# A change to a kernel

A Trainium2 kernel in raw Bass. Each change is traced through the code before it is run; then its result is given, and at the end why.

## The inputs

From the reference program:

~~~python
kernel_name = 'mk_decoder_postln_d2_seqx_r8_660d67'
~~~

The reference program's inputs, by name, type and shape:

~~~text
x: float32 [4, 256, 256]
ctx_512: float32 [4, 256, 64]
L0_attn_Wq: float32 [256, 256]
L0_attn_Wk: float32 [64, 256]
L0_attn_Wv: float32 [64, 256]
L0_attn_memory: float32 [64, 64]
L0_attn_memory_norm: float32 [64, 1]
L0_attn_memory_weight: float32 [1]
L0_xattn_Wq: float32 [64, 64]
L0_xattn_Wk: float32 [64, 64]
L0_xattn_gamma_raw: float32 []
L0_ffn_w_gate: float32 [256, 8]
L0_ffn_wi_0: float32 [8, 256, 128]
L0_ffn_wi_1: float32 [8, 256, 128]
L0_ffn_wo: float32 [8, 128, 256]
L1_attn_rms1_w: float32 [256]
L1_attn_rms2_w: float32 [256]
L1_attn_Wq: float32 [256, 1536]
L1_attn_Wk: float32 [256, 1536]
L1_attn_Wv: float32 [256, 3072]
L1_attn_Wa: float32 [256, 32]
L1_attn_Wb: float32 [256, 32]
L1_attn_Wg: float32 [256, 3072]
L1_attn_dt_bias: float32 [32]
L1_attn_A_log: float32 [32]
L1_attn_conv_q_w: float32 [1536, 4]
L1_attn_conv_k_w: float32 [1536, 4]
L1_attn_conv_v_w: float32 [3072, 4]
L1_attn_gnorm_w: float32 [96]
L1_attn_Wo: float32 [3072, 256]
L1_attn_W1: float32 [256, 704]
L1_attn_W3: float32 [256, 704]
L1_attn_W2: float32 [704, 256]
L1_xattn_Wq: float32 [256, 256]
L1_xattn_Wkv_expand: float32 [512, 64]
L1_xattn_Wout: float32 [256, 256]
L1_ffn_router_w: float32 [8, 256]
L1_ffn_shared_gate: float32 [176, 256]
L1_ffn_shared_up: float32 [176, 256]
L1_ffn_shared_down: float32 [256, 176]
L1_ffn_w_gate: float32 [8, 176, 256]
L1_ffn_w_up: float32 [8, 176, 256]
L1_ffn_w_down: float32 [8, 256, 176]
~~~

## The kernel

This version passes the check below. Parts that the changes do not touch are left out, as marked.

~~~python
import numpy as np
import concourse.bass as bass
from concourse import mybir
from contextlib import ExitStack
F32 = mybir.dt.float32
BF16 = mybir.dt.bfloat16
ALU = mybir.AluOpType
ACT = mybir.ActivationFunctionType
AX = mybir.AxisListType
P = 128
B, S, D = 4, 256, 256
N = B * S
# ... lines 13 to 17 left out
class Steps:
    def __init__(self, eng, sem, passed):
        self.eng, self.sem, self.passed, self.base, self.k = eng, sem, passed, 0, 0
    def done(self, ins):
        ins.then_inc(self.sem, 1)
        self.k += 1
    def wait(self, alone=False):
# ... lines 25 to 28 left out
        self.before, self.per = self.base + self.k, per
# ... lines 30 to 33 left out
def build(nc, A, out, stages=6, start=0):
    ctx = ExitStack()
    with ctx:
# ... lines 37 to 43 left out
        def wk(name, shape, dt=F32):
            n = int(np.prod(shape[1:]))
            words = -(-n // (2 if dt == BF16 else 1))
            words += words % 2
            ap = arena[0:shape[0], arena_at[0]:arena_at[0] + words]
            arena_at[0] += words
            assert arena_at[0] <= ARENA, (name, arena_at[0])
            ap = (ap.bitcast(BF16) if dt == BF16 else ap)[:, 0:n]
            dims = " ".join(f"d{i}" for i in range(1, len(shape)))
            return ap.rearrange(f"p ({dims}) -> p {dims}", **{f"d{i}": shape[i] for i in range(1, len(shape))})
        bank = [ctx.enter_context(nc.psum_tensor(f"bank{i}", [P, 512], F32)) for i in range(8)]
# ... lines 55 to 246 left out
        def attn0_act(act):
            act.wait_ge(a0_loaded, 16 * 9)
            act.activation(a0_w[:, 1:2], a0_w[:, 0:1], ACT.Exp, scale=-1.0).then_inc(a0_exp, 1)
# ... lines 250 to 255 left out
            act.activation(a0_elu[:, :, :], a0_neg[:, :, :], ACT.Exp).then_inc(a0_exp, 1)
# ... lines 257 to 294 left out
        def attn0_dve(dve):
# ... lines 296 to 312 left out
            for i in range(NT):
# ... lines 314 to 319 left out
                dve.tensor_tensor(res[:, t:t + 2, :].rearrange("p t (g two n) -> p t g two n", two=2, n=DKV)[:, :, :, odd, :],
                                  dots[:, :, :, 0:DKV],
                                  a0_den[:, i, :].rearrange("p (t g) -> p t g", t=2).unsqueeze(3)
                                  .to_broadcast([P, 2, NQ // 2, DKV]), ALU.mult).then_inc(a0_mem_read, 1)
# ... lines 324 to 410 left out
        def xattn0_act(act):
# ... lines 412 to 415 left out
            with act.Fori(0, B) as b:
# ... lines 417 to 421 left out
                act.activation(x1_sig[:, :, :].rearrange("p a n -> p (a n)"), bank[1][:, :], ACT.Sigmoid,
                               scale=X1_SCALE).then_inc(x1_sim_ready, 1)
        def xattn0_dve(dve):
# ... lines 425 to 429 left out
            with dve.Fori(0, B) as b:
# ... lines 431 to 433 left out
                for r in range(ROUNDS):
# ... lines 435 to 438 left out
                    st_.wait(alone=True)
                    if r < ROUNDS - 1:
# ... lines 441 to 443 left out
                        st_.wait(alone=True)
# ... lines 445 to 498 left out
        def weights_dve(dve, time, chosen_only):
# ... lines 500 to 509 left out
            st.done(dve.tensor_tensor(rt_w[:, :, :], rt_w[:, :, :],
                                      rt_one[:, :].unsqueeze(2).to_broadcast([P, NT, E]), ALU.mult))
            st.wait()
        def exp_logits_act(act, time):
            act.wait_ge(rt_shifted, time)
            act.activation(rt_exp[:, :, :], rt_exp[:, :, :], ACT.Exp).then_inc(rt_exp_ready, 1)
# ... lines 516 to 519 left out
        m2_wo = [sb(f"m2_wo{i}", [DFF, D]) for i in range(2)]
# ... lines 521 to 533 left out
        def moe0_stream(sp):
            with sp.Fori(0, E // 2) as e2:
                for i in range(2):
                    e = e2 * 2 + i
                    sp.wait_ge(m2_down, e * 4 + 4)
                    for dst, name in ((m2_wi[0][i], "m2_wi0"), (m2_wi[1][i], "m2_wi1")):
                        sp.dma_start(dst[:, :, :].unsqueeze(1),
                                     A[name].rearrange("e (c p) n -> p e c n", p=P)[:, bass.ds(e, 1), :, :])\
                            .then_inc(m2_w[i], 16)
                    sp.dma_start(m2_wo[i][:, :].unsqueeze(1),
                                 A["m2_wo"].rearrange("e p n -> p e n")[:, bass.ds(e, 1), :]).then_inc(m2_w[i], 16)
        def moe0_pe(pe):
# ... lines 546 to 553 left out
            with pe.Fori(0, E // 2) as e2:
                for i in range(2):
# ... lines 556 to 564 left out
                    def down(half):
                        pe.wait_ge(m2_hidden, e * 2 + half + 3)
                        for pair in range(2):
                            pe.wait_ge(m2_added, e * 4 + half * 2 + pair + 1)
                            for j in range(2):
                                ins = pe.matmul(bank[4 + 2 * half + pair][:, j * D:(j + 1) * D],
# ... lines 571 to 585 left out
        def moe0_dve(dve):
# ... lines 587 to 597 left out
            with dve.Fori(0, E) as e:
# ... lines 599 to 603 left out
                for q in range(4):
                    dve.wait_ge(m2_added, e * 4 + q + 1)
                    dve.wait_ge(m2_down, e * 4 + q + 9)
                    for j in range(2):
                        t = 2 * q + j
                        ins = dve.scalar_tensor_tensor(res[:, t, :], bank[4 + q][:, j * D:(j + 1) * D],
# ... lines 610 to 613 left out
        H, DK, DV = 32, 48, 96
        HG = 4
        NG = H // HG
        KP = 64
# ... lines 618 to 621 left out
        U = ST * HG
        BLK = 32
        FF, FC = 704, 8
        FP = FF // FC
        g3_wk = sb("g3_wk", [P, DC, HG, KP])
        g3_wq = sb("g3_wq", [P, DC, HG, KP])
        g3_wv = sb("g3_wv", [P, DC, GV])
        g3_wg = sb("g3_wg", [P, DC, GV])
        g3_wo = sb("g3_wo", [P, VC, D])
# ... lines 631 to 639 left out
        minus_pairs = sb("minus_pairs", [P, BLK])
        ident_blk = sb("ident_blk", [P, BLK])
        quadrant = sb("quadrant", [P, 4, BLK])
        y_mask = sb("y_mask", [P, 4, BLK // 2])
        h_T = x_T
        g3_ms = wk("g3_ms", [P, NT])
        g3_sqx = wk("g3_sqx", [P, D])
# ... lines 647 to 650 left out
        hb = wk("hb", [P, DC, S])
        tb = wk("tb", [P, 4, ST, HG])
# ... lines 653 to 657 left out
        kS, qS = (wk(n, [P, 2, S]) for n in ("kS", "qS"))
        kM = wk("kM", [P, HG, S])
        vS = wk("vS", [P, VC, S])
        gM = wk("gM", [P, ST, HG, P])
        Dx = wk("Dx", [P, ST, HG, P])
        Dm = gM
        Am = wk("Am", [P, U, P])
        Pm = wk("Pm", [P, ST, HG, P])
        PT = wk("PT", [P, ST, HG, P])
        sq = wk("sq", [P, ST, 2 * HG, KP])
        ss = wk("ss", [P, ST, 2 * HG])
        rn = wk("rn", [P, ST, 2 * HG])
        rb = wk("rb", [P, ST, HG])
# ... lines 671 to 676 stand in the diff
        R = wk("R", [P, ST, HG, DV])
        KSs = wk("KSs", [P, HG, DV])
        T_c, TT_c = (wk(n, [P, U, BLK]) for n in ("T_c", "TT_c"))
        Yc = wk("Yc", [P, U, BLK // 2])
        Y2 = wk("Y2", [P, U, BLK])
        T64 = wk("T64", [64, U, 64])
        Y3 = wk("Y3", [64, U, 64])
        TTf = wk("TTf", [P, U, P])
# ... lines 685 to 688 left out
        ms = wk("ms", [P, U])
# ... lines 690 to 697 left out
        f3_w2 = wk("f3_w2", [FP, FC, D])
        f3_act = [wk(f"f3_act{i}", [FP, 512]) for i in range(2)]
        f3_hid = wk("f3_hid", [FP, FC, N])
        h_tok = wk("h_tok", [P, NT, D])
        g3_wo_arrived, g3_wo_good, g3_loaded, g3_w, g3_zero, g3_masks, pe_passed = (
            sem(n) for n in ("g3_wo_arrived", "g3_wo_good", "g3_loaded", "g3_w", "g3_zero", "g3_masks", "pe_passed"))
        g3_cleared = sem("g3_cleared")
        rms_sum, rms_ms, rms_root, rms_tok, rms_blocks, rms_T = (
            sem(n) for n in ("rms_sum", "rms_ms", "rms_root", "rms_tok", "rms_blocks", "rms_T"))
# ... lines 707 to 717 stand in the diff
        AHEAD = LOOP_SEMS["dve_front"].split()
        L, nth = {}, {}
        for group, members in LOOP_SEMS.items():
            group_sem = sem("l_" + group)
            for n, name in enumerate(members.split()):
                L[name], nth[name] = group_sem, (n + 1, len(members.split()))
# ... lines 724 to 729 left out
        def rms_act(act, time, src):
# ... lines 731 to 739 left out
            for half in range(2):
                for c in range(DC):
                    n += 1
                    act.wait_ge(rms_blocks, 4 * time + n)
                    act.activation(h_T[:, c, half * 512:(half + 1) * 512], bank[4 + 2 * c + half][:, :], ACT.Copy,
                                   scale=g3_rms[:, time, c:c + 1]).then_inc(rms_T, 1)
        def rms_dve(dve, time, src):
            st = chains["dve"]
            dve.wait_ge(rms_sum, NT * (time + 1))
            dve.tensor_scalar(g3_ms[:, :], g3_ms[:, :], 1.0 / D, 1e-5, ALU.mult, ALU.add).then_inc(rms_ms, 1)
# ... lines 750 to 765 left out
        def gdn_sync(sp):
# ... lines 767 to 774 left out
            for i, name in enumerate(("g3_ck", "g3_cq")):
                for hh in range(2):
                    loads.append((g3_ck[KP * hh:KP * hh + DK, i, :, :],
                                  A[name].rearrange("(m a d) k -> a d m k", a=2, d=DK)[hh]))
# ... lines 779 to 782 left out
        def gdn_stream(sp):
# ... lines 784 to 791 left out
            def load_wo(hg):
                sp.dma_start(g3_wo[:, :, :].unsqueeze(1),
# ... lines 794 to 816 left out
        def gdn_pe(pe):
# ... lines 818 to 831 left out
            def step(it, hg, front, back, outp):
                def ready(name, alone=False):
                    pe.wait_ge(L[name], after(name, it))
                    if alone:
                        pe.sem_inc(pe_passed, 1)
                def project(name, w, dst):
                    for m in range(2):
                        for c in range(DC):
                            ins = pe.matmul(dst[:, m * S:(m + 1) * S],
                                            w[:, c, 2 * m:2 * m + 2, :].rearrange("p h d -> p (h d)"), hb[:, c, :],
                                            start=(c == 0), stop=(c == DC - 1))
                    ins.then_inc(L[name], 1)
                def project_v(parts):
                    for m in parts:
                        for c in range(DC):
                            ins = pe.matmul(bank[6 + m // 2][:, (m % 2) * S:(m % 2 + 1) * S],
                                            g3_wv[:, c, m * P:(m + 1) * P], hb[:, c, :],
                                            start=(c == 0), stop=(c == DC - 1))
                    if m == VC - 1:
                        ins.then_inc(L["proj_v"], 1)
                def gate(st):
                    for c in range(DC):
                        ins = pe.matmul(bank[4 + st][:, 0:GV], hb[:, c, st * P:(st + 1) * P], g3_wg[:, c, :],
# ... lines 855 to 857 left out
                def level_y(n):
                    s = LEVELS[n]
                    if n:
                        pe.wait_ge(L["lev_t"], it * 4 + n)
                        pe.sem_inc(pe_passed, 1)
                    for u in range(U):
                        for q in range(4):
                            r = slice(BLK * q, BLK * q + BLK)
                            ins = pe.matmul(bank[0][r, u * 16:(u + 1) * 16].rearrange("p (b s) -> p b s", s=s),
                                            Am[r, u, BLK * q:BLK * q + BLK],
                                            TT_c[r, u, :].rearrange("p (b two s) -> p b two s", two=2, s=s)[:, :, 1, :],
                                            start=True, stop=True)
                    ins.then_inc(L["lev_y"], 1)
                def level_z(n):
                    pe.wait_ge(L["lev_ym"], it * 4 + n + 1)
                    pe.sem_inc(pe_passed, 1)
                    for u in range(U):
                        for q in range(4):
                            r = slice(BLK * q, BLK * q + BLK)
                            ins = pe.matmul(bank[1][r, u * 16:(u + 1) * 16], T_c[r, u, :], Yc[r, u, :],
                                            start=True, stop=True)
                    ins.then_inc(L["lev_z"], 1)
                def transpose_P(st):
                    for h in range(HG):
                        ins = pe.transpose(bank[2 + st][:, h * P:(h + 1) * P], Pm[:, st, h, :], ident[:, :])
                    if st:
                        ins.then_inc(L["PTb"], 1)
# ... lines 885 to 898 stand in the diff
                    for st in range(ST):
                        ins = pe.matmul(bank[6 + st][:, :], upto[:, :], gM[:, st, :, :].rearrange("p h n -> p (h n)"),
                                        start=True, stop=True)
                    ins.then_inc(L["L"], 1)
                def tok_kq():
                    ready("q_s")
                    for st in range(ST):
                        for i, src in enumerate((kS, qS)):
# ... lines 907 to 909 left out
                    ins.then_inc(L["tok_kq"], 1)
                def outputs_T():
                    if back:
# ... lines 913 to 919 left out
                if front:
                    pe.wait_ge(g3_w, (hg + 1) * 16 * 6)
                    pe.wait_ge(L["Pm"], before("Pm", it))
                    ready("hb")
                    project("proj_k", g3_wk, bank[4])
                    project("proj_q", g3_wq, bank[5])
                pe.wait_ge(L["handed"], it + 1)
                pe.sem_inc(pe_passed, 1)
                if back:
                    level_y(0)
                if front:
                    project_v((0, 1))
                if back:
                    level_z(0)
                if front:
                    project_v((2,))
                    ready("x_q")
                    gate(0)
                if back:
                    level_y(1)
                if front:
                    gate(1)
                if back:
                    transpose_P(0)
                    transpose_P(1)
                    level_z(1)
                if front:
                    exponents()
                if back:
                    level_y(2)
                if front:
# ... lines 951 to 964 stand in the diff
                    for st in range(ST):
                        for m in range(VC):
                            ins = pe.matmul(bank[3][:, st * D:(st + 1) * D], oT[:, st, m, :], g3_wo[:, m, :],
# ... lines 968 to 984 stand in the diff
                            e = slice(64 * q, 64 * q + BLK)
                            ins = pe.matmul(bank[1][e, u * BLK:(u + 1) * BLK], T_c[e, u, :], Y2[e, u, :],
                                            start=True, stop=True)
                    ins.then_inc(L["z2"], 1)
                if back:
                    if outp:
                        ready("oT", alone=True)
                    for u in range(U):
# ... lines 993 to 1010 stand in the diff
                                        start=True, stop=True)
# ... lines 1012 to 1019 stand in the diff
                    ready("d0s")
                    for h in range(HG):
# ... lines 1022 to 1029 stand in the diff
                        for m in range(2):
                            ins = pe.matmul(bank[i][:, 2 * m * DV:(2 * m + 2) * DV], kq2[:, i, m, :],
# ... lines 1032 to 1041 stand in the diff
                        ins = pe.matmul(bank[2][:, h * DV:(h + 1) * DV], TTf[:, HG + h, :], R[:, 1, h, :],
                                        start=True, stop=True)
                    ins.then_inc(L["d1"], 1)
                    for st in range(ST):
                        if st:
                            ready("d1s")
                        for h in range(HG):
# ... lines 1049 to 1067 left out
            for t in range(NT):
                for ic in range(FC):
                    ins = pe.matmul(bank[4 + t // 2][:, (t % 2) * D:(t % 2 + 1) * D], f3_hid[:, ic, t * P:(t + 1) * P],
# ... lines 1071 to 1073 left out
        def gdn_act(act):
            act.wait_ge(g3_loaded, 16 * 12)
            rms_act(act, 0, x_tok)
            act.activation(g3_bias[:, 1, :], g3_bias[:, 1, :], ACT.Exp).then_inc(t3_exp, 1)
            act.wait_ge(t3_ab, 1)
            ab = bank[0][:, :].rearrange("p (t n) -> p t n", t=NT)
            act.activation(tabs[:, 1, :, :], ab[:, :, H:], ACT.Exp, scale=-1.0).then_inc(t3_exp, 1)
            act.wait_ge(t3_neg, 1)
            act.activation(g3_t2[:, :, :], g3_t2[:, :, :], ACT.Exp).then_inc(t3_exp, 1)
            act.wait_ge(t3_one, 1)
            act.activation(g3_t2[:, :, :], g3_t2[:, :, :], ACT.Ln).then_inc(t3_ln, 1)
            act.wait_ge(t3_G, 1)
            act.activation(tabs[:, 2:4, :, :].rearrange("p i t h -> p (i t h)"), bank[1][:, :], ACT.Exp)\
                .then_inc(t3_done, 1)
            def step(it, front, back, outp):
                def ready(name):
                    act.wait_ge(L[name], after(name, it))
                def project(name, src, x, y, m0, n):
                    ready("proj_" + name)
                    for m in range(n):
                        p = bank[src + m // 2][:, (m % 2) * S:(m % 2 + 1) * S]
                        act.activation(x[:, m, PAD:], p, ACT.Copy)
                        ins = act.activation(y[:, m, :], p, ACT.Copy, scale=cwb[:, m0 + m, CS - 1:CS])
                    ins.then_inc(L["x_" + name], 1)
                if front:
                    ready("small")
# ... lines 1100 to 1103 left out
                if front:
                    project("q", 5, xq, yq, 2, 2)
                if outp:
                    ready("ms")
                    act.activation(ms[:, :], ms[:, :], ACT.Ln).then_inc(L["msl"], 1)
                    ready("msl")
                    act.activation(ms[:, :], ms[:, :], ACT.Exp, scale=-0.5).then_inc(L["rs"], 1)
                if front:
                    project("v", 6, xv, yv, 4, 3)
                    ready("y_k")
                    act.activation(kS[:, :, :], yk[:, :, :], ACT.Silu)
                    for hh in range(2):
                        r = slice(KP * hh, KP * hh + DK)
                        ins = act.activation(kM[r, hh::2, :], yk[r, :, :], ACT.Silu)
                    ins.then_inc(L["k_s"], 1)
# ... lines 1119 to 1122 left out
                    ins.then_inc(L["gate_s"], 1)
                if back:
# ... lines 1125 to 1128 left out
                if front:
                    ready("y_q")
                    act.activation(qS[:, :, :], yq[:, :, :], ACT.Silu).then_inc(L["q_s"], 1)
                    ready("y_v")
                    act.activation(vS[:, :, :], yv[:, :, :], ACT.Silu).then_inc(L["v_s"], 1)
                    ready("L")
                    for st in range(ST):
                        ins = act.activation(Dx[:, st, :, :].rearrange("p h n -> p (h n)"), bank[6 + st][:, :], ACT.Exp)
                    ins.then_inc(L["D"], 1)
                    ready("tok_kq")
                    for st in range(ST):
                        ins = act.activation(sq[:, st, :, :].rearrange("p h n -> p (h n)"), bank[4 + st][:, :], ACT.Square)
                    ins.then_inc(L["sq"], 1)
                if outp:
                    ready("oTb")
                    for st in range(ST):
# ... lines 1145 to 1162 stand in the diff
                        ins = act.activation(TTf[e, :, 64 * q + BLK:64 * q + 64],
                                             bank[1][e, 0:U * BLK].rearrange("p (u n) -> p u n", u=U), ACT.Copy,
                                             scale=-1.0)
# ... lines 1166 to 1171 stand in the diff
                    act.activation(Y3[:, :, :].rearrange("p u n -> p (u n)"), bank[0][0:64, :], ACT.Copy)\
                        .then_inc(L["y3s"], 1)
                if back:
                    ready("z3")
                    act.activation(TTf[0:64, :, 64:P], bank[1][0:64, :].rearrange("p (u n) -> p u n", u=U), ACT.Copy,
                                   scale=-1.0).then_inc(L["TTf"], 1)
                    for d, src, dst in (("d0", bank[2], dl[:, 0, :, :]), ("s1", bank[3], S1[:, :, :]),
# ... lines 1179 to 1189 left out
                act.wait_ge(f3_up, n + 1)
                act.activation(f3_act[n % 2][:, :], bank[2 * (n % 2)][0:FP, :], ACT.Silu).then_inc(f3_silu, 1)
        def gdn_pool(pool):
            st_ = chains["pool"]
            pool.wait_ge(t3_done, 1)
            for t in (xk, xq, xv):
# ... lines 1196 to 1201 stand in the diff
            pool.sem_inc(g3_cleared, 1)
            def step(it, hg, b, front, back, outp):
                def ready(name):
                    pool.wait_ge(L[name], after(name, it))
                    pool.sem_inc(pool_passed, 1)
                if front:
                    pool.wait_ge(L["gate"], it + 1)
                    pool.sem_inc(pool_passed, 1)
                    pool.tensor_copy(hb[:, :, :], h_T[:, :, bass.ds(b * S, S)]).then_inc(L["hb"], 1)
                    pool.tensor_copy(cwb[:, 0:4, :].rearrange("p (i m) k -> p i m k", i=2),
                                     g3_ck[:, :, bass.ds(hg * 2, 2), :])
                    pool.tensor_copy(cwb[:, 4:, :], g3_cv[:, bass.ds(hg * VC, VC), :]).then_inc(L["small"], 1)
                pool.wait_ge(L["handed"], it + 1)
                pool.sem_inc(pool_passed, 1)
                if front:
                    pool.tensor_copy(tb[:, :, :, :], tabs[:, :, bass.ds(b * ST, ST), bass.ds(hg * HG, HG)])\
                        .then_inc(L["tb"], 1)
                if outp:
                    ready("Xg")
                    pool.tensor_tensor(gtw[:, :, :].rearrange("p a (h v) -> p (a h) v", v=DV),
                                       gt[:, :, :].rearrange("p a (h v) -> p (a h) v", v=DV),
                                       g3_gn[:, :].unsqueeze(1).to_broadcast([P, U, DV]), ALU.mult)\
                        .then_inc(L["gtw"], 1)
                if front:
                    pool.wait_ge(L["tb"], after("tb", it))
                    for st in range(ST):
                        ins = pool.tensor_tensor(gM[:, st, :, :], below[:, :].unsqueeze(1).to_broadcast([P, HG, P]),
                                                 tb[:, 0, st, :].unsqueeze(2).to_broadcast([P, HG, P]), ALU.mult)
                    ins.then_inc(L["gM"], 1)
                if back:
# ... lines 1232 to 1238 stand in the diff
                        .then_inc(L["diag"], 1)
                if front:
                    ready("D")
                    ready("L")
                    for st in range(ST):
# ... lines 1244 to 1250 stand in the diff
                        r = slice(BLK * q, BLK * q + BLK)
                        ins = pool.tensor_tensor(T_c[r, :, :], Am[r, :, BLK * q:BLK * q + BLK],
                                                 minus_pairs[r, :].unsqueeze(1).to_broadcast([BLK, U, BLK]), ALU.mult)
                    ins.then_inc(L["T1"], 1)
                    ready("T1")
                    ready("qs")
                    for i, src in enumerate((kS, qS)):
                        ins = pool.tensor_copy(kq2[:, i, :, :], src[:, :, P:S])
                    ins.then_inc(L["kq2"], 1)
# ... lines 1260 to 1263 left out
        def gdn_dve(dve):
# ... lines 1265 to 1271 left out
            st_.done(dve.tensor_tensor(g3_t1[:, :, :], ab[:, :, 0:H],
                                       g3_bias[:, 0, :].unsqueeze(1).to_broadcast([P, NT, H]), ALU.add))
# ... lines 1274 to 1285 left out
            dve.tensor_tensor(tabs[:, 0, :, :], g3_t1[:, :, :], g3_bias[:, 1, :].unsqueeze(1).to_broadcast([P, NT, H]),
# ... lines 1287 to 1292 left out
            dve.sem_inc(L["Pm"], len(AHEAD))
            def step(it, b, front, back, outp):
                def ready(name):
                    dve.wait_ge(L[name], after(name, it))
# ... lines 1297 to 1308 left out
                def mask_y(n):
                    dve.wait_ge(L["lev_y"], it * 4 + n + 1)
                    dve.tensor_tensor(Yc[:, :, :], bank[0][:, 0:U * 16].rearrange("p (u n) -> p u n", u=U),
                                      y_mask[:, n, :].unsqueeze(1).to_broadcast([P, U, 16]), ALU.mult)\
                        .then_inc(L["lev_ym"], 1)
                def subtract_z(n):
                    s = LEVELS[n]
                    dve.wait_ge(L["lev_z"], it * 4 + n + 1)
                    st_.done(dve.tensor_tensor(odd_cols(TT_c, s), odd_cols(TT_c, s),
                                               bank[1][:, 0:U * 16].rearrange("p (u b s) -> p u b s", u=U, s=s),
                                               ALU.subtract))
                    st_.wait()
                    dve.transpose(T_c[:, :, :].rearrange("p u n -> p (u n)"),
                                  TT_c[:, :, :].rearrange("p u n -> p (u n)")).then_inc(L["lev_t"], 1)
# ... lines 1323 to 1327 left out
                if back:
# ... lines 1329 to 1333 left out
                if front:
                    for tap in range(CS - 1):
                        conv_tap("k", xk, yk, 0, 2, tap)
                if back:
                    subtract_z(0)
                if front:
                    for tap in range(CS - 1):
                        conv_tap("q", xq, yq, 2, 2, tap)
                if back:
                    mask_y(1)
                if front:
                    conv_tap("v", xv, yv, 4, 3, 0)
                if back:
                    subtract_z(1)
                if front:
                    conv_tap("v", xv, yv, 4, 3, 1)
                    conv_tap("v", xv, yv, 4, 3, 2)
                if back:
                    mask_y(2)
                if outp:
                    ready("Xg")
                    ready("rs")
                    dve.tensor_tensor(og[:, :, :].rearrange("p a (h v) -> p (a h) v", v=DV),
                                      og[:, :, :].rearrange("p a (h v) -> p (a h) v", v=DV),
                                      ms[:, :].unsqueeze(2).to_broadcast([P, U, DV]), ALU.mult).then_inc(L["og"], 1)
                if back:
# ... lines 1360 to 1365 stand in the diff
                    dve.tensor_scalar(ss[:, :, :], ss[:, :, :], 1e-6, None, ALU.add).then_inc(L["ss"], 1)
                if back:
                    subtract_z(3)
                if outp:
                    ready("out")
                    dve.tensor_tensor(res[:, bass.ds(b * ST, ST), :].rearrange("p a n -> p (a n)"),
                                      res[:, bass.ds(b * ST, ST), :].rearrange("p a n -> p (a n)"), bank[3][:, :],
                                      ALU.add).then_inc(L["done"], 1)
# ... lines 1374 to 1380 stand in the diff
                    st_.wait()
                    ready("KK")
                    if back:
                        ready("y3")
                    for u in range(U):
# ... lines 1386 to 1400 stand in the diff
                                               cg[:, :].unsqueeze(2).to_broadcast([P, HG, DV]), ALU.mult))
                    st_.wait()
                    dve.tensor_tensor(R[:, 1, :, :], R[:, 1, :, :], KSs[:, :, :], ALU.subtract).then_inc(L["R1"], 1)
                    ready("qs")
                    st_.done(dve.tensor_tensor(X[:, 1, :, :], bank[1][:, 0:GV].rearrange("p (h v) -> p h v", h=HG),
                                               gam[:, :].unsqueeze(2).to_broadcast([P, HG, DV]), ALU.mult))
                if front:
                    ready("QK")
                    ready("Dm")
                    for st in range(ST):
                        ins = dve.tensor_tensor(Pm[:, st, :, :].rearrange("p h n -> p (h n)"), bank[4 + st][:, :],
                                                Dm[:, st, :, :].rearrange("p h n -> p (h n)"), ALU.mult)
                    ins.then_inc(L["Pm"], 1)
                    ready("tok_v")
                    if back:
                        ready("d1")
                    for st in range(ST):
                        ins = dve.tensor_tensor(R[:, st, :, :], bank[6 + st][:, 0:GV].rearrange("p (h v) -> p h v", h=HG),
                                                rb[:, st, :].unsqueeze(2).to_broadcast([P, HG, DV]), ALU.mult)
                    ins.then_inc(L["R"], 1)
                    ready("T1")
                    st_.done(dve.tensor_tensor(T_c[:, :, :], T_c[:, :, :],
                                               ident_blk[:, :].unsqueeze(1).to_broadcast([P, U, BLK]), ALU.add))
                    st_.wait()
                    st_.done(dve.transpose(TT_c[:, :, :].rearrange("p u n -> p (u n)"),
                                           T_c[:, :, :].rearrange("p u n -> p (u n)")))
                if back:
                    if not front:
                        st_.wait()
                    ready("o")
                    st_.done(dve.tensor_tensor(X[:, 0, :, :], bank[3][:, 0:GV].rearrange("p (h v) -> p h v", h=HG),
                                               rqb[:, 0, :].unsqueeze(2).to_broadcast([P, HG, DV]), ALU.mult))
# ... lines 1433 to 1435 left out
                    st_.done(dve.tensor_tensor(X[:, 1, :, :], X[:, 1, :, :],
                                               rqb[:, 1, :].unsqueeze(2).to_broadcast([P, HG, DV]), ALU.mult))
                    st_.wait()
                if front:
                    st_.done(dve.tensor_scalar(rqb[:, :, :], rq, float(DK) ** -0.5, None, ALU.mult))
                    st_.done(dve.tensor_copy(gam[:, :], tb[:, 2, 1, :]))
                    st_.done(dve.tensor_tensor(cg[:, :], cc[:, 1, :], tb[:, 2, 1, :], ALU.mult))
                    st_.wait()
                    ready("kq2")
                if front or back:
# ... lines 1446 to 1471 left out
        def constants3_pool(pool):
# ... lines 1473 to 1477 left out
            for t, v in ((quadrant, 0.0), (below, 1.0), (upto, 1.0), (lower, 1.0), (y_mask, 1.0), (minus_pairs, -1.0)):
                st.done(pool.memset(t[(slice(None),) * len(t.shape)], v))
# ... lines 1480 to 1485 left out
            for q in range(P // BLK):
                r = slice(BLK * q, BLK * q + BLK)
                st.done(pool.tensor_copy(ident_blk[r, :], ident[r, BLK * q:BLK * q + BLK]))
# ... lines 1489 to 1498 left out
            for q in range(P // BLK):
                st.done(pool.memset(quadrant[BLK * q:BLK * q + BLK, q, :], 1.0))
# ... lines 1501 to 1503 left out
        XH, XD = 16, D // 16
# ... lines 1505 to 1507 left out
        x4_wq = sb("x4_wq", [P, DC, D])
        x4_wk = sb("x4_wk", [DCTX, D])
        x4_wv = sb("x4_wv", [DCTX, D])
        x4_wo = sb("x4_wo", [P, DC, D])
# ... lines 1512 to 1546 left out
        def xattn1_sync(sp):
            for dst, src in ((x4_wq[:, :, :], A["x4_wqT"].rearrange("(c p) n -> p c n", p=P)),
                             (x4_wk[:, :], A["x4_wkvT"][:, 0:D]), (x4_wv[:, :], A["x4_wkvT"][:, D:]),
# ... lines 1550 to 2044 left out
~~~

## The check

Each version is built for the chip and then run in the instruction-level simulator with its race detector on. The run must end, and the outputs must be finite and agree with the reference within bounds. A version can fail by a data race, a semaphore race, a deadlock, NaN or inf, wrong values, a read of memory that it has not written, or a refusal by the build. The simulator fills memory that was never written with NaN and refuses most reads of bytes that still belong to an earlier tile.

## Change 1, to the kernel above

~~~diff
--- before.py
+++ after.py
@@ -671,6 +671,7 @@
         cc = wk("cc", [P, ST, HG])
         cg = wk("cg", [P, HG])
         kdM = wk("kdM", [P, HG, P])
+        kdN = wk("kdN", [P, HG, P])
         kq2 = wk("kq2", [P, 2, 2, P])
         rqb = wk("rqb", [P, ST, HG])
         gam = wk("gam", [P, HG])
@@ -707,11 +708,11 @@
         t3_ab, t3_neg, t3_exp, t3_one, t3_ln, t3_g, t3_G, t3_done = (
             sem(n) for n in ("t3_ab", "t3_neg", "t3_exp", "t3_one", "t3_ln", "t3_g", "t3_G", "t3_done"))
         LOOP_SEMS = {
-            "pool_front": "hb small tb gM Dm T1 kq2", "pe_front": "proj_k proj_q proj_v L tok_kq KK tok_v QK",
-            "act_front": "x_k x_q x_v k_s gate_s q_s v_s D sq rn_log rn", "dve_front": "y_k y_q y_v ss A kd Pm R",
+            "pool_front": "hb small tb gM Dm kdM T1 kq2", "pe_front": "proj_k proj_q proj_v L tok_kq KK0 KK QK0 tok_v0 QK tok_v",
+            "act_front": "x_k x_q x_v k_s gate_s q_s v_s D sq rn_log rn", "dve_front": "y_k y_q y_v kd ss A0 A Pm R",
             "gate": "gate", "handed": "handed",
             "lev_y": "lev_y", "lev_ym": "lev_ym", "lev_z": "lev_z", "lev_t": "lev_t", "PTb": "PTb", "PT": "PT",
-            "pair_banks": "y2 z2 w2 y3 z3", "pair_s": "y2s z2s w2s y3s TTf", "diag": "diag",
+            "pair_banks": "y2 z2 w2 y3 z3", "pair_s": "y2s z2s w2s y3s TTf", "diag": "diagT diag",
             "delta_banks": "d0 s1 ks qs d1 o", "delta_s": "d0s s1s d1s", "R1": "R1",
             "sqx": "sqx", "ms": "ms", "Xg": "Xg", "gtw": "gtw", "rs": "msl rs", "og": "og", "oTb": "oTb", "oT": "oT",
             "out": "out", "done": "done"}
@@ -885,14 +886,12 @@
                 def tok_v(st):
                     for m in range(VC):
                         ins = pe.transpose(bank[6 + st][:, m * P:(m + 1) * P], vS[:, m, st * P:(st + 1) * P], ident[:, :])
-                    if st:
-                        ins.then_inc(L["tok_v"], 1)
+                    ins.then_inc(L["tok_v" if st else "tok_v0"], 1)
                 def products(name, dst, src, st):
                     for h in range(HG):
                         ins = pe.matmul(bank[dst + st][:, h * P:(h + 1) * P], src[:, h // 2, st * P:(st + 1) * P],
                                         kM[:, h, st * P:(st + 1) * P], start=True, stop=True)
-                    if st:
-                        ins.then_inc(L[name], 1)
+                    ins.then_inc(L[name if st else name + "0"], 1)
                 def exponents():
                     ready("gM")
                     ready("x_v")
@@ -951,14 +950,26 @@
                     tok_kq()
                 if back:
                     level_z(2)
+                if front:
+                    ready("D")
+                    products("KK", 6, kS, 0)
+                if back:
+                    level_y(3)
                 if outp:
                     outputs_T()
-                if front:
-                    ready("D")
-                    products("KK", 6, kS, 0)
+                if back:
+                    level_z(3)
+                if front:
                     products("KK", 6, kS, 1)
                 if back:
-                    level_y(3)
+                    pe.wait_ge(L["lev_t"], it * 4 + 4)
+                    pe.sem_inc(pe_passed, 1)
+                    for u in range(U):
+                        for q in range(2):
+                            e, o = slice(64 * q, 64 * q + BLK), slice(64 * q + BLK, 64 * q + 64)
+                            ins = pe.matmul(bank[0][e, u * BLK:(u + 1) * BLK], Am[o, u, 64 * q:64 * q + BLK],
+                                            TT_c[o, u, :], start=True, stop=True)
+                    ins.then_inc(L["y2"], 1)
                 if outp:
                     pe.wait_ge(g3_wo_good, it + 1)
                     ready("oT")
@@ -968,17 +979,6 @@
                                             start=(m == 0), stop=(m == VC - 1))
                     ins.then_inc(L["out"], 1)
                 if back:
-                    level_z(3)
-                if back:
-                    pe.wait_ge(L["lev_t"], it * 4 + 4)
-                    pe.sem_inc(pe_passed, 1)
-                    for u in range(U):
-                        for q in range(2):
-                            e, o = slice(64 * q, 64 * q + BLK), slice(64 * q + BLK, 64 * q + 64)
-                            ins = pe.matmul(bank[0][e, u * BLK:(u + 1) * BLK], Am[o, u, 64 * q:64 * q + BLK],
-                                            TT_c[o, u, :], start=True, stop=True)
-                    ins.then_inc(L["y2"], 1)
-                if back:
                     ready("y2s", alone=True)
                     for u in range(U):
                         for q in range(2):
@@ -993,18 +993,32 @@
                         ins = pe.matmul(bank[2][BLK:64, u * BLK:(u + 1) * BLK], Y2[0:BLK, u, :], T_c[0:BLK, u, :],
                                         start=True, stop=True)
                     ins.then_inc(L["w2"], 1)
+                if front:
+                    ready("kd")
+                    ready("sq")
+                    products("QK", 4, qS, 0)
                 if back:
                     ready("z2s")
-                    ready("diag", alone=True)
+                    pe.sem_inc(pe_passed, 1)
                     for u in range(U):
                         ins = pe.matmul(bank[0][0:64, u * 64:(u + 1) * 64], Am[64:P, u, 0:64], TTf[64:P, u, 64:P],
                                         start=True, stop=True)
                     ins.then_inc(L["y3"], 1)
-                    ready("y3s", alone=True)
+                if front:
+                    ready("A0")
+                    ready("v_s")
+                    tok_v(0)
+                if back:
+                    ready("y3s")
+                    ready("diag")
+                    ready("w2s", alone=True)
                     for u in range(U):
                         ins = pe.matmul(bank[1][0:64, u * 64:(u + 1) * 64], T64[:, u, :], Y3[:, u, :],
                                         start=True, stop=True)
                     ins.then_inc(L["z3"], 1)
+                if front:
+                    products("QK", 4, qS, 1)
+                if back:
                     ready("TTf")
                     for h in range(HG):
                         ins = pe.matmul(bank[2][:, h * DV:(h + 1) * DV], TTf[:, h, :], R[:, 0, h, :],
@@ -1012,8 +1026,7 @@
                     ins.then_inc(L["d0"], 1)
                 if front:
                     ready("A")
-                    ready("v_s")
-                    tok_v(0)
+                    tok_v(1)
                 if back:
                     if outp:
                         ready("done")
@@ -1022,8 +1035,6 @@
                         ins = pe.matmul(bank[3][:, h * DV:(h + 1) * DV], kdM[:, h, :], dl[:, 0, h, :],
                                         start=True, stop=True)
                     ins.then_inc(L["s1"], 1)
-                if front:
-                    tok_v(1)
                 if back:
                     ready("s1s")
                     for i in range(2):
@@ -1032,10 +1043,6 @@
                                             S1[:, 2 * m:2 * m + 2, :].rearrange("p h v -> p (h v)"),
                                             start=True, stop=True)
                         ins.then_inc(L["qs" if i else "ks"], 1)
-                if front:
-                    ready("kd")
-                    products("QK", 4, qS, 0)
-                    products("QK", 4, qS, 1)
                 if back:
                     ready("R1")
                     for h in range(HG):
@@ -1145,18 +1152,19 @@
                         ins = act.activation(oT[:, st, :, :].rearrange("p m n -> p (m n)"), bank[2 + st][:, 0:GV],
                                              ACT.Copy)
                     ins.then_inc(L["oT"], 1)
-                if front:
-                    ready("ss")
-                    act.activation(rn[:, :, :], ss[:, :, :], ACT.Ln).then_inc(L["rn_log"], 1)
-                    ready("rn_log")
-                    act.activation(rn[:, :, :], rn[:, :, :], ACT.Exp, scale=-0.5).then_inc(L["rn"], 1)
                 if back:
                     ready("y2")
                     for q in range(2):
                         e = slice(64 * q, 64 * q + BLK)
                         ins = act.activation(Y2[e, :, :].rearrange("p u n -> p (u n)"), bank[0][e, 0:U * BLK], ACT.Copy)
                     ins.then_inc(L["y2s"], 1)
-                    ready("diag")
+                if front:
+                    ready("ss")
+                    act.activation(rn[:, :, :], ss[:, :, :], ACT.Ln).then_inc(L["rn_log"], 1)
+                    ready("rn_log")
+                    act.activation(rn[:, :, :], rn[:, :, :], ACT.Exp, scale=-0.5).then_inc(L["rn"], 1)
+                if back:
+                    ready("diagT")
                     ready("z2")
                     for q in range(2):
                         e = slice(64 * q, 64 * q + BLK)
@@ -1166,6 +1174,7 @@
                     ins.then_inc(L["z2s"], 1)
                 if back:
                     ready("w2")
+                    ready("diag")
                     act.activation(T64[BLK:64, :, 0:BLK], bank[2][BLK:64, 0:U * BLK].rearrange("p (u n) -> p u n", u=U),
                                    ACT.Copy, scale=-1.0).then_inc(L["w2s"], 1)
                     ready("y3")
@@ -1196,6 +1205,7 @@
                 st_.done(pool.memset(t[:, :, 0:PAD], 0.0))
             st_.done(pool.memset(kM[:, :, :], 0.0))
             st_.done(pool.memset(kdM[:, :, :], 0.0))
+            st_.done(pool.memset(kdN[:, :, :], 0.0))
             for t in (TTf, T64, Am, T_c, TT_c, Pm, R, kq2, X, gt, gtw, rqb, gam, cg):
                 st_.done(pool.memset(t[(slice(None),) * len(t.shape)], 0.0))
             st_.wait()
@@ -1232,7 +1242,8 @@
                     pool.wait_ge(L["lev_t"], it * 4 + 4)
                     pool.tensor_tensor(TTf[:, :, :].rearrange("p u (q n) -> p u q n", q=4),
                                        TT_c[:, :, :].unsqueeze(2).to_broadcast([P, U, 4, BLK]),
-                                       quadrant[:, :, :].unsqueeze(1).to_broadcast([P, U, 4, BLK]), ALU.mult)
+                                       quadrant[:, :, :].unsqueeze(1).to_broadcast([P, U, 4, BLK]), ALU.mult)\
+                        .then_inc(L["diagT"], 1)
                     pool.tensor_tensor(T64[:, :, :].rearrange("p u (q n) -> p u q n", q=2),
                                        T_c[0:64, :, :].unsqueeze(2).to_broadcast([64, U, 2, BLK]),
                                        quadrant[0:64, 0:2, :].unsqueeze(1).to_broadcast([64, U, 2, BLK]), ALU.mult)\
@@ -1244,7 +1255,11 @@
                         ins = pool.tensor_tensor(Dm[:, st, :, :], Dx[:, st, :, :],
                                                  lower[:, :].unsqueeze(1).to_broadcast([P, HG, P]), ALU.mult)
                     ins.then_inc(L["Dm"], 1)
-                    ready("Dm")
+                    ready("kd")
+                    if back:
+                        ready("s1")
+                    pool.tensor_copy(kdM[:, :, :], kdN[:, :, :]).then_inc(L["kdM"], 1)
+                    ready("kdM")
                     ready("A")
                     ready("w2")
                     for q in range(4):
@@ -1360,6 +1375,14 @@
                     subtract_z(2)
                     mask_y(3)
                 if front:
+                    ready("tok_kq")
+                    ready("tb")
+                    for hh in range(2):
+                        ins = dve.tensor_tensor(
+                            kdN[:, hh::2, KP * hh:KP * hh + KP],
+                            bank[4][:, 0:2 * P].rearrange("p (m a d) -> p m a d", m=2, a=2)[:, :, hh, :],
+                            tb[:, 3, 0, hh::2].unsqueeze(2).to_broadcast([P, 2, KP]), ALU.mult)
+                    ins.then_inc(L["kd"], 1)
                     ready("sq")
                     st_.done(dve.tensor_reduce(ss[:, :, :], sq[:, :, :, :], AX.X, ALU.add))
                     st_.wait()
@@ -1374,7 +1397,6 @@
                 rk, rq = rn[:, :, 0:HG], rn[:, :, HG:]
                 if front:
                     ready("rn")
-                    ready("tb")
                     st_.done(dve.tensor_tensor(rb[:, :, :], rk, tb[:, 1, :, :], ALU.mult))
                     st_.wait()
                     st_.done(dve.tensor_tensor(cc[:, :, :], rb[:, :, :], rk, ALU.mult))
@@ -1386,15 +1408,8 @@
                         st, h = u // HG, u % HG
                         ins = dve.scalar_tensor_tensor(Am[:, u, :], bank[6 + st][:, h * P:(h + 1) * P],
                                                        cc[:, st, h:h + 1], Dx[:, st, h, :], ALU.mult, ALU.mult)
-                    ins.then_inc(L["A"], 1)
-                    if back:
-                        ready("s1")
-                    for hh in range(2):
-                        ins = dve.tensor_tensor(
-                            kdM[:, hh::2, KP * hh:KP * hh + KP],
-                            bank[4][:, 0:2 * P].rearrange("p (m a d) -> p m a d", m=2, a=2)[:, :, hh, :],
-                            tb[:, 3, 0, hh::2].unsqueeze(2).to_broadcast([P, 2, KP]), ALU.mult)
-                    ins.then_inc(L["kd"], 1)
+                        if h == HG - 1:
+                            ins.then_inc(L["A" if st else "A0"], 1)
                 if back:
                     ready("ks")
                     st_.done(dve.tensor_tensor(KSs[:, :, :], bank[0][:, 0:GV].rearrange("p (h v) -> p h v", h=HG),
~~~

### Trace

1. Diff, in order.
   - New arena buffer `kdN`, `[P, HG, P]` F32.
   - `LOOP_SEMS`: adds `kdM`, `KK0`, `QK0`, `tok_v0`, `A0`, `diagT`; moves `kd` before `ss`.
   - `tok_v` and `products` increment for both `st`.
   - PE: `KK` split around `level_y(3)`, `outputs_T` and `level_z(3)`; `y2` before `out`; `QK` and `tok_v` halves spread through the back part; `y3` drops the `diag` wait, `z3` gains `diag` and `w2s`.
   - ACT: `y2s` before `rn`; `z2s` waits `diagT`; `w2s` waits `diag`.
   - Pool: clears `kdN`, signals `diagT`, copies `kdN` to `kdM`.
   - DVE: `kd` written early into `kdN`; `A0` signalled inside the `A` loop.

2. Space. `kdN` takes 4*128 = 512 words, 2048 bytes per partition. `wk` asserts against `ARENA`, whose value is left out, so the total cannot be formed; growth is small.

3. Do shared counters still rise in listed order? PE front issues proj_k, proj_q, proj_v, L, tok_kq, KK0, KK, QK0, tok_v0, QK, tok_v: eleven, as listed. Pool issues hb, small, tb, gM, Dm, kdM, T1, kq2: eight. DVE issues y_k, y_q, y_v, kd, ss, A0, A, Pm, R: nine, and the initial increment uses `len(AHEAD)`, so it becomes 9 too. `diagT diag` are two Pool instructions in order. Each group has one incrementing engine in the loop. The counts agree.

4. `A0`: u=0..3 has st=0, and the increment falls at h=3, u=3; `A` falls at u=7. `tok_v(0)` overwrites bank 6 after `ready("A0")`, when all four bank 6 reads are complete. `tok_v(1)` overwrites bank 7 after `A`. Both are closed for a first, middle or last trip.

5. `KK0` in bank 6. `ready("D")` means ACT has read banks 6 and 7 for the exponentials. `D` follows `k_s` and `q_s` in its group, so `kS` and `kM` exist. DVE reads only after `ready("KK")`, which is above `KK0`.

6. `QK0` in bank 4. The old contents of bank 4 are read by DVE for `kd` and by ACT for `Square`. PE has `ready("kd")` and `ready("sq")`. Bank 5 was read by `Square` only, and the same `sq` wait covers `QK` for st=1. `Pm` waits for `QK`, the later value.

7. Does the early `kd` see complete data? DVE has `ready("tok_kq")` and `ready("tb")`. `tb[:, 3, 0]` is therefore present. The later `rb` read of `tb` lost its own `ready("tb")`, but that wait now stands earlier on the same engine.

8. Does the early `kd` meet another engine in bank 4? ACT waits `tok_kq` and squares banks 4 and 5. DVE waits `tok_kq` and `tb` and reads bank 4; its `ready("sq")` follows. Nothing orders these two reads. Formerly `kd` followed `rn`, hence `sq`. No byte is written, so the values have no read-write hazard. The Trainium skill's PSUM page, however, counts ScalarE read with VectorE read on one bank and quadrant as a collision. On the chip this is a real exposure. Whether the simulator's detector counts two reads is not shown; the check words a race as accesses nothing orders, with bank conflicts among them. This stays open.

9. `kdN` lifetime. Pool clears it beside `kdM`. DVE writes columns 0:64 for even heads and 64:128 for odd; the complementary halves stay zero, and the copy carries both. The next write is a trip later; Pool's copy precedes `kq2`, for which DVE does `ready("kq2")` before ending its front part.

10. `kdM` lifetime. PE reads it in `s1`. Pool overwrites after `ready("kd")` and, with back, `ready("s1")`, which is this trip's last read. The next trip's `s1` needs the copy: DVE's `ready("kq2")` is above `kdM` in the same group, and PE waits `L["handed"]` at its start. The printed lines do not show the `handed` increment, only the wait beside it. The first trip's `s1` reads the `kdM` that Pool cleared.

11. Cycle through Pool? Pool now waits `s1` before T1. PE reaches `s1` past `kd`, `sq`, `z2s`, `A0`, `v_s`, `y3s`, `diag`, `w2s`, `TTf`, `A`, `d0s` and, with outp, `done`. `diag` is issued by Pool before `Dm`. None needs `kdM`, T1 or kq2 of this trip. DVE needs T1 only after waiting `d1`, which PE issues after `s1`. No cycle.

12. Cycle through ACT or DVE? ACT now waits `y2` before `ss`. PE's `y2` needs `lev_t` 4 from `subtract_z(3)`; DVE reaches it after `kd`, `sq` and `ss`, and ACT issued `sq` earlier. `mask_y(3)` precedes `kd` and needs `lev_y` 4, which PE issues after `KK0`, needing ACT's `D` only. DVE's `A` waits `y3`; PE issues `y3` before waiting `A0`. ACT's `z2s` needs `rn_log`, its own, then `diagT` and `z2`. All advance.

13. `TTf` and `T64`. `z2s` writes `TTf` after `diagT`; PE's `y3` reads `TTf` after `z2s`, which covers Pool's write. `w2s` writes `T64` after `diag`; PE's `z3` waits `y3s`, `diag`, `w2s`, and `w2s` lies below `y3s`. Each write and read is covered.

14. Banks 0, 1, 2, 3. `y2` overwrites bank 0 after `lev_t` 4, past `mask_y(3)`; `y3` after `z2s`, past `y2s`. `z2` overwrites bank 1 after `subtract_z(3)`. `w2` in bank 2 keeps its `oT` wait; `out` in bank 3 keeps its own. `d0` in bank 2 waits `TTf`, past `w2s`. Lines 913 to 919 inside `outputs_T` are left out, but only its place moved.

15. `Am`: DVE rewrites it after `y3`, the last PE reader, with `y2` earlier. Pool's T1 still waits `A` and `w2` before touching `T_c`. `pe_passed` increments stay equal per trip: the `diag` one became a bare `sem_inc`, and the `y3s` one moved to `w2s`.

16. Weighing. Values, counters and progress close on printed lines, but for the `handed` increment and the left-out lines inside `outputs_T`. The riskiest access is DVE's bank 4 read for `kdN` beside ACT's `Square`: its overwrite is closed by `ready("kd")` and `ready("sq")` before `QK0`, while the two reads remain unordered. If the detector treats read with read as a conflict, the failure is B; as a hazard on data there is none. The forecast leans to a pass, with that exposure and the unseen arena limit as the remaining doubt.

Verdict before the run: it passes the check (chance of passing: 66 in 100).

### Result

The version failed with a data race.

~~~text
PsumBankConflict: PSUM bank conflict (core 0): DVE READ(bank4) and the earlier Activation READ(bank4) both use PSUM bank 4, partitions 0-31, and nothing orders them: the earlier instruction is Activation instruction #392 and engine DVE is only synchronized with Activation instructions through #391.
Prior Instruction I-1201 : ACT Activation wait:S[l_pe_front]>=R[Activation_tmp_1198] out=[dt.float32@arena_set+13914:[[26624, 128], [1, 512]]] in=[dt.float32@bank4_set:[[512, 128], [1, 512]], 0, 1, 0] func=ActivationFunctionType.Square 
Current Instruction I-2343 : DVE TensorTensor wait:S[l_pool_front]>=R[DVE_tmp_2340] out=[dt.float32@arena_set+15502:[[26624, 128], [256, 2], [1, 64]]] in=[dt.float32@bank4_set:[[512, 128], [128, 2], [1, 64]], dt.float32@arena_set+2336:[[26624, 128], [2, 2], [0, 64]]] op=AluOpType.mult 
~~~

## Trying a fix

Step 8 found this fault and left it open. Activation #392 is the `Square` of bank 4 that writes `sq`; the DVE `TensorTensor` I-2343 is the early `kdN` product. DVE is synchronized only through #391, because its `ready("sq")` stands below that product.

~~~diff
--- before.py
+++ after.py
@@ -1378,4 +1378,5 @@
                     ready("tok_kq")
                     ready("tb")
+                    ready("sq")
                     for hh in range(2):
                         ins = dve.tensor_tensor(
@@ -1384,5 +1385,4 @@
                             tb[:, 3, 0, hh::2].unsqueeze(2).to_broadcast([P, 2, KP]), ALU.mult)
                     ins.then_inc(L["kd"], 1)
-                    ready("sq")
                     st_.done(dve.tensor_reduce(ss[:, :, :], sq[:, :, :, :], AX.X, ALU.add))
                     st_.wait()
~~~

The moved wait counts the second `Square`, so both reads of banks 4 and 5 are over before DVE reads bank 4. `ss` stays below the same wait. ACT reaches `sq` without needing `kd`, so no cycle appears, and no increment or space total changes. The remaining risk is another fault in the reordered PE or Pool steps, or in left-out lines, that the first message hid; a pass is likely. Chance of passing: 82 in 100.

The patched version passed the check.

The run confirms that with `ready("sq")` above the `kdN` product the version passes in the simulator; the patched version was not run on a chip. The patch cures the fault: the two bank 4 reads are now ordered. It gives up any overlap of the `kdN` product with the `Square` pair, but keeps `kdN`, the early `kd` and the split halves. Moving the product below the `ss` reduction would order the two reads too, but if it went below the `ss` increment, `kd` would also have to follow `ss` in `LOOP_SEMS`.

## Why change 1 failed

The Trainium skill's PSUM page gives the deciding rule: two engines may not use one bank and quadrant unordered, reads against reads included. Before the change, DVE passed its own `ready("sq")` above the old `kdM` write. The second `Square` makes that increment and ScalarE is strict FIFO.

A chip is exposed too: the page reports `PSUM_COLLISION` with status 1004 and mostly wrong data when such reads overlap.

The trace in hindsight. Step 8 found the pair and cited the page that counts read with read as a collision, then left the matter open with "Whether the simulator's detector counts two reads is not shown". Step 16 forecast a pass.

Step 8's own wording of the check puts bank conflicts among races; the check as printed above does not spell that out. Taken with the page's rule on reads, that wording was enough to forecast a data race. Step 16's "as a hazard on data there is none" is also wrong: the page says colliding reads mostly return wrong data even though neither read writes the bank.

The counts behind step 3 hold: eleven, eight and nine. The passing run of the patched version showed no second fault behind the first.

To carry over. When a PSUM access moves above a wait on another engine's result, check whether that wait also kept the two engines' accesses to the bank apart; unordered accesses by two of TensorE, ScalarE and VectorE to one bank and quadrant are a fault by themselves, reads against reads included.
